# A change to a kernel

A Trainium2 kernel in raw Bass. Each change is traced through the code before it is run; then its result is given, and at the end why.

## The inputs

The reference program's inputs, by name, type and shape:

~~~text
x: float32 [16, 512, 256]
adj: float32 [16, 512, 512]
L0_gnn_W: float32 [256, 256]
L0_gnn_b: float32 [256]
L1_gnn_W1: float32 [256, 256]
L1_gnn_b1: float32 [256]
L1_gnn_W2: float32 [256, 256]
L1_gnn_b2: float32 [256]
L1_gnn_W3: float32 [256, 256]
L1_gnn_b3: float32 [256]
~~~

## The kernel

This version passes the check below. Parts that the changes do not touch are left out, as marked.

~~~python
from contextlib import ExitStack
import concourse.bass as bass
from concourse import mybir
ALU = mybir.AluOpType
ACT = mybir.ActivationFunctionType
F32 = mybir.dt.float32
F32R = mybir.dt.float32r
P = 128
RING = 3
DMA = 16
EPS = 1e-5
ONES = 2
H_ROW = 320
WARM = 18
SEAM = 64
def build(nc, xT, x, adjT, adj, w0, w1, w2, w3, b0, b1, b2, b3, out):
    NB = x.shape[0]
    T = x.shape[2]
    F = x.shape[3]
    KF = F // P
    N = T * P
    TURNS = (NB - 1) // RING
    assert NB == TURNS * RING + 1
    with ExitStack() as ctx:
        def sb(name, shape, dt):
            return ctx.enter_context(nc.sbuf_tensor(name, shape, dt))
        def sem(name):
            return ctx.enter_context(nc.semaphore(name))
        xT_raw = sb("xT_raw", [P, T, F], F32)
        x_raw = sb("x_raw", [P, T, F], F32)
        adj_raw = sb("adj_raw", [P, T, N], F32)
        adj_rows = sb("adj_rows", [P, T, N], F32)
        w_raw = sb("w_raw", [P, 4, KF, F], F32)
        b0_all = sb("b0_all", [P, F], F32)
        b3_all = sb("b3_all", [P, F], F32)
        b1_col = sb("b1_col", [P, KF], F32)
        b2_col = sb("b2_col", [P, KF], F32)
# ... lines 38 to 40 left out
        def pair(name, shape):
            return sb(name + "_hi", shape, F32R), sb(name + "_lo", shape, F32R)
        w_hi, w_lo = pair("w", [P, 4, KF, F])
        adj_hi, adj_lo = pair("adj", [P, RING, T, N])
        x1_hi, x1_lo = pair("x1", [P, T, F])
        s2_hi, s2_lo = pair("s2", [P, T, F])
        inv_rows = sb("inv_rows", [P, T], F32)
        std1 = sb("std1", [P, T], F32)
        xT_hi, xT_lo = pair("xT", [P, T, F])
        g_hi, g_lo = pair("g", [P, KF, N])
        x2_hi, x2_lo = pair("x2", [P, KF, N])
        x3_hi, x3_lo = pair("x3", [P, KF, N])
        s3_hi, s3_lo = pair("s3", [P, T, F])
        h_hi, h_lo = pair("h", [P, T, H_ROW])
        xb = sb("xb", [P, T, F], F32)
        v1 = sb("v1", [P, T, F], F32)
        x1 = sb("x1", [P, T, F], F32)
# ... lines 58 to 68 left out
        bank_b = [ctx.enter_context(nc.psum_tensor(f"bank_b{j}", [P, 512], F32)) for j in range(T)]
        bank_a = [ctx.enter_context(nc.psum_tensor(f"bank_a{j}", [P, 512], F32)) for j in range(T)]
        w_loaded = [sem(f"w{n}_loaded") for n in range(4)]
        b_loaded = [sem(f"b{n}_loaded") for n in range(4)]
        xT0_loaded = [sem(f"xT0_half{n}_loaded") for n in range(2)]
        xT_loaded = sem("xT_loaded")
        x_loaded = sem("x_loaded")
        adj_loaded = [sem(f"adj_half{n}_loaded") for n in range(2)]
        adj1_loaded = [sem(f"adj1_half{n}_loaded") for n in range(2)]
        adj0_even_split = sem("adj0_even_split")
        x1_loaded = sem("x1_loaded")
        rows_loaded = sem("rows_loaded")
        rows_ready = sem("rows_ready")
        inv_rows_ready = sem("inv_rows_ready")
        stored = sem("stored")
        eps_set = sem("eps_set")
        zeros_set = sem("zeros_set")
# ... lines 86 to 93 left out
        adj_split = sem("adj_split")
        xb_ready = sem("xb_ready")
        p0_done = sem("p0_done")
        p1_done = sem("p1_done")
        p2_done = sem("p2_done")
        p3_done = sem("p3_done")
        p4_done = sem("p4_done")
        p5_done = sem("p5_done")
        p6_done = sem("p6_done")
        p7_done = sem("p7_done")
        h_hi_ready = sem("h_hi_ready")
        h_split = sem("h_split")
        inv_ready = sem("inv_ready")
        v1_ready = sem("v1_ready")
# ... lines 108 to 113 left out
        x1_hi_ready = sem("x1_hi_ready")
        x1_split = sem("x1_split")
        g_hi_ready = sem("g_hi_ready")
        g_split = sem("g_split")
        x2_hi_ready = sem("x2_hi_ready")
        x2_split = sem("x2_split")
        s2_hi_ready = sem("s2_hi_ready")
        s2_split = sem("s2_split")
        x3_hi_ready = sem("x3_hi_ready")
# ... lines 123 to 130 left out
        y_ready = sem("y_ready")
        def at(batch, per, n):
            turn, r = batch
            return turn * (RING * per) + (r * per + n)
        def out_of(batch):
            return v1 if batch is LAST else y
        def before(batch, n=1):
            return batch[0], batch[1] - n
        def slot(batch):
            return batch[1] % RING
        FIRST, LAST = (0, 0), (TURNS - 1, RING)
        second = before(FIRST, -1)
        def three_passes(pe, acc, st, mv, start, stop):
            pe.matmul(acc, st[0], mv[0], start=start, stop=False)
            pe.matmul(acc, st[0], mv[1], start=False, stop=False)
            return pe.matmul(acc, st[1], mv[0], start=False, stop=stop)
        adj1_raw = adj_rows
        xT1_raw, x1_raw = y, v2
        s3_last_hi, s3_last_lo = h_hi[:, :, 0:F], h_lo[:, :, 0:F]
        block = ctx.enter_context(nc.Block())
        @block.sync
        def _(sp):
            sp.sem_inc(stored, DMA)
            def half_of(half, n):
                return slice(half * n // 2, (half + 1) * n // 2)
            sp.sem_inc(rows_ready, 2 * T)
            sp.dma_start(w_raw[:, 0, :, :], w0).then_inc(w_loaded[0], DMA)
            for half in range(2):
                tiles = half_of(half, T)
                sp.dma_start(xT_raw[:, tiles, :], xT[0, :, tiles, :]).then_inc(xT0_loaded[half], DMA)
            sp.wait_ge(adj_loaded[1], DMA)
            sp.dma_start(xT1_raw[:, :, :], xT[1]).then_inc(xT_loaded, DMA)
            for half in range(2):
                tiles = half_of(half, T)
                sp.dma_start(adj1_raw[:, tiles, :], adjT[1, :, tiles, :]).then_inc(adj1_loaded[half], DMA)
            sp.dma_start(w_raw[:, 1, :, :], w1).then_inc(w_loaded[1], DMA)
            sp.dma_start(x1_raw[:, :, :], x[1]).then_inc(x1_loaded, DMA)
            sp.dma_start(w_raw[:, 2, :, :], w2).then_inc(w_loaded[2], DMA)
            sp.dma_start(b1_col[:, :], b1).then_inc(b_loaded[1], DMA)
            sp.dma_start(b2_col[:, :], b2).then_inc(b_loaded[2], DMA)
            sp.dma_start(b3_all[:, :], b3.partition_broadcast(P)).then_inc(b_loaded[3], DMA)
            sp.dma_start(w_raw[:, 3, :, :], w3).then_inc(w_loaded[3], DMA)
            def load(i):
                for half in range(2):
                    tiles = half_of(half, T)
                    sp.wait_ge(adj_split, i * T + ((half + 1) * T // 2 - T))
                    sp.dma_start(adj_raw[:, tiles, :], adjT[i, :, tiles, :]).then_inc(adj_loaded[half], DMA)
                sp.wait_ge(xT_split, i * 2)
                sp.dma_start(xT_raw[:, :, :], xT[i]).then_inc(xT_loaded, DMA)
                sp.wait_ge(xb_ready, i * T)
                sp.dma_start(x_raw[:, :, :], x[i]).then_inc(x_loaded, DMA)
                sp.wait_ge(rows_ready, i * T)
                sp.dma_start(adj_rows[:, :, :], adj[i]).then_inc(rows_loaded, DMA)
            with sp.Fori(2, NB) as i:
                load(i)
                sp.wait_ge(y_ready, (i - 1) * T)
                sp.dma_start(out[i - 2], y[:, :, :]).then_inc(stored, DMA)
            sp.wait_ge(y_ready, (NB - 1) * T)
            sp.dma_start(out[NB - 2], y[:, :, :]).then_inc(stored, DMA)
            for j in range(T):
                sp.wait_ge(y_ready, (NB - 1) * T + j + 1)
                sp.dma_start(out[NB - 1, :, j, :], out_of(LAST)[:, j, :]).then_inc(stored, DMA)
            sp.wait_ge(stored, (1 + NB - 1 + T) * DMA)
        @block.tensor
        def _(pe):
            def xw_product(done, bank, st, n, ready):
                for j in range(T):
                    ready(j)
                    for k in range(KF):
                        mm = three_passes(pe, bank[j][:, 0:F], (st[0](k, j), st[1](k, j)),
                                          (w_hi[:, n, k, :], w_lo[:, n, k, :]), k == 0, k == KF - 1)
                    mm.then_inc(done, 1)
            def columns(t):
                return lambda k, j: t[:, k, j * P:(j + 1) * P]
            def seam(bank):
                pe.matmul(bank[:, 0:SEAM], zeros[:, 0:P], zeros[:, 0:SEAM], start=True, stop=True)
            def features(t):
                return lambda k, j: t[:, j, k * P:(k + 1) * P]
            def p0(nxt, reader, read, banks=bank_b):
                def ready(j):
                    if j % (T // 2) == 0:
                        pe.wait_ge(xT_split, at(nxt, 2, j // (T // 2) + 1))
                    if reader is not None:
                        pe.wait_ge(reader, at(read, T, j + 1))
                        if j == 0:
                            seam(banks[0])
                xw_product(p0_done, banks, (features(xT_hi), features(xT_lo)), 0, ready)
            def warm_up():
                pe.wait_ge(zeros_set, 1)
                for _ in range(WARM):
                    pe.matmul(bank_a[T - 1][:, 0:F], zeros[:, 0:P], zeros[:, :], start=True, stop=True)
            def p0_first():
                for j in range(T):
                    half = j // (T // 2)
                    pe.wait_ge(xT_hi_ready, half + 1)
                    for k in range(KF):
                        pe.matmul(bank_b[j][:, 0:F], features(xT_hi)(k, j), w_hi[:, 0, k, :], start=k == 0, stop=False)
                    pe.wait_ge(w0_split, 1)
                    for k in range(KF):
                        pe.matmul(bank_b[j][:, 0:F], features(xT_hi)(k, j), w_lo[:, 0, k, :], start=False, stop=False)
                    pe.wait_ge(xT_split, half + 1)
                    for k in range(KF):
                        mm = pe.matmul(bank_b[j][:, 0:F], features(xT_lo)(k, j), w_hi[:, 0, k, :],
                                       start=False, stop=k == KF - 1)
                    mm.then_inc(p0_done, 1)
            def p1_first(tiles):
                for k in range(T):
                    pe.wait_ge(h_split, max(k + 1, len(tiles)))
                    if k % 2 == 0:
                        pe.wait_ge(adj0_even_split, k // 2 + 1)
                    else:
                        pe.wait_ge(adj_split, k + 1)
                    for j in tiles:
                        cols = slice(j * P, (j + 1) * P)
                        mm = three_passes(pe, bank_b[j][:, 0:F + ONES],
                                          (adj_hi[:, 0, k, cols], adj_lo[:, 0, k, cols]),
                                          (h_hi[:, k, 0:F + ONES], h_lo[:, k, 0:F + ONES]), k == 0, k == T - 1)
                        if k == T - 1:
                            mm.then_inc(p1_done, 1)
            def p2_first():
                for k in range(T):
                    pe.wait_ge(x1_split, k + 1)
                    for f in range(KF):
                        cols = slice(f * P, (f + 1) * P)
                        mm = three_passes(pe, bank_a[2 + f][:, :], (x1_hi[:, k, cols], x1_lo[:, k, cols]),
                                          (adj_hi[:, 0, k, :], adj_lo[:, 0, k, :]), k == 0, k == T - 1)
                        if k == T - 1:
                            mm.then_inc(p2_done, 1)
            def p1(new, tiles=range(T)):
                pe.wait_ge(h_split, at(new, T, T))
                pe.wait_ge(adj_split, at(new, T, T))
                s = slot(new)
                width = F + ONES if new is second else F
                for j in tiles:
                    if new is second:
                        pe.wait_ge(v1_ready, j + 1)
                    cols = slice(j * P, (j + 1) * P)
                    for k in range(T):
                        mm = three_passes(pe, bank_b[j][:, 0:width],
                                          (adj_hi[:, s, k, cols], adj_lo[:, s, k, cols]),
                                          (h_hi[:, k, 0:width], h_lo[:, k, 0:width]), k == 0, k == T - 1)
                    mm.then_inc(p1_done, 1)
            def adj_product_T(batch, done, banks, st, split):
                s = slot(batch)
                for f in range(KF):
                    cols = slice(f * P, (f + 1) * P)
                    for k in range(T):
                        if f == 0:
                            pe.wait_ge(split, at(batch, T, k + 1))
                        mm = three_passes(pe, banks[f][:, :], (st[0][:, k, cols], st[1][:, k, cols]),
                                          (adj_hi[:, s, k, :], adj_lo[:, s, k, :]), k == 0, k == T - 1)
                    mm.then_inc(done, 1)
            def p2(new):
                adj_product_T(new, p2_done, bank_a[2:4], (x1_hi, x1_lo), x1_split)
            def p3(new):
                pe.wait_ge(g_split, at(new, KF, KF))
                for f in range(KF):
                    cols = slice(f * P, (f + 1) * P)
                    for k in range(KF):
                        mm = three_passes(pe, bank_a[f][:, :], (w_hi[:, 1, k, cols], w_lo[:, 1, k, cols]),
                                          (g_hi[:, k, :], g_lo[:, k, :]), k == 0, k == KF - 1)
                    mm.then_inc(p3_done, 1)
            def p4(old):
                pe.wait_ge(x2_split, at(old, KF, KF))
                xw_product(p4_done, bank_a, (columns(x2_hi), columns(x2_lo)), 2, lambda j: None)
            def p5(old):
                adj_product_T(old, p5_done, bank_a[0:2], (s2_hi, s2_lo), s2_split)
            def p6(old, reader, read):
                def ready(j):
                    pe.wait_ge(reader, at(read, T, j + 1))
                    if j == 0:
                        seam(bank_b[0])
                pe.wait_ge(x3_split, at(old, KF, KF))
                xw_product(p6_done, bank_b, (columns(x3_hi), columns(x3_lo)), 3, ready)
            def p6_last(old):
                for k in range(KF):
                    pe.wait_ge(x3_split, at(LAST, KF, k + 1))
                    for j in range(T):
                        cols = slice(j * P, (j + 1) * P)
                        if k == 0 and j < T // 2:
                            pe.wait_ge(v2_ready, at(old, T, j + 1))
                        mm = three_passes(pe, bank_b[j][:, 0:F], (x3_hi[:, k, cols], x3_lo[:, k, cols]),
                                          (w_hi[:, 3, k, :], w_lo[:, 3, k, :]), k == 0, k == KF - 1)
                        if k == KF - 1:
                            mm.then_inc(p6_done, 1)
            def p7(old, tiles=range(T), banks=bank_b):
                pe.wait_ge(s3_split, at(old, T, T))
                hi, lo = (s3_last_hi, s3_last_lo) if old is LAST else (s3_hi, s3_lo)
                s = slot(old)
                for j in tiles:
                    cols = slice(j * P, (j + 1) * P)
                    for k in range(T):
                        mm = three_passes(pe, banks[j][:, 0:F],
                                          (adj_hi[:, s, k, cols], adj_lo[:, s, k, cols]),
                                          (hi[:, k, :], lo[:, k, :]), k == 0, k == T - 1)
                    mm.then_inc(p7_done, 1)
            def step(new):
                old, nxt = before(new), before(new, -1)
                p5(old)
                p2(new)
                p6(old, v1_ready, new)
                p3(new)
                p7(old)
                p0(nxt, v2_ready, old)
                p4(new)
                p1(nxt)
            warm_up()
            pe.wait_ge(w0_hi_ready, 1)
            p0_first()
            pe.wait_ge(ones_set, 2 * T)
            p1_first(range(0, T // 2))
            p1_first(range(T // 2, T))
            p0(second, None, None, bank_a)
            p1(second, range(0, 1))
            p2_first()
            p1(second, range(1, 2))
            pe.wait_ge(w_split, 1)
            p3(FIRST)
            p1(second, range(2, 3))
            pe.wait_ge(w_split, 3)
            p4(FIRST)
# ... lines 352 to 370 left out
        def _(act):
            def copy_hi(dst, src):
                return act.activation(dst, src, ACT.Copy)
            def split_w(n):
                act.wait_ge(w_loaded[n], DMA)
                copy_hi(w_hi[:, n, :, :], w_raw[:, n, :, :]).then_inc(w_hi_ready, 1)
            def split_xT(nxt, half):
                tiles = slice(half * T // 2, (half + 1) * T // 2)
                if nxt is FIRST:
                    act.wait_ge(xT0_loaded[half], DMA)
                else:
                    act.wait_ge(xT_loaded, at(nxt, DMA, 0))
                    act.wait_ge(p0_done, at(nxt, T, 0))
                raw = xT1_raw if nxt is second else xT_raw
                copy_hi(xT_hi[:, tiles, :], raw[:, tiles, :]).then_inc(xT_hi_ready, 1)
            def split_adj(nxt, k):
                if k % (T // 2) == 0:
                    if nxt is FIRST:
                        act.wait_ge(adj_loaded[k // (T // 2)], DMA)
                    elif nxt is second:
                        act.wait_ge(adj1_loaded[k // (T // 2)], DMA)
                    else:
                        act.wait_ge(adj_loaded[k // (T // 2)], at(nxt, DMA, 0))
                raw = adj1_raw if nxt is second else adj_raw
                copy_hi(adj_hi[:, slot(nxt), k, :], raw[:, k, :]).then_inc(adj_hi_ready, 1)
            def row_sum(nxt, j):
                if j == 0:
                    act.wait_ge(rows_loaded, at(nxt, DMA, -DMA))
                act.activation(adj_rows[:, j, :], adj_rows[:, j, :], ACT.Copy,
                               accum_out=rows[:, j:j + 1]).then_inc(rows_ready, 1)
            def h(new, banks=bank_b, tiles=range(T)):
                for j in tiles:
                    act.wait_ge(p0_done, at(new, T, j + 1))
                    copy_hi(h_hi[:, j, 0:F], banks[j][:, 0:F]).then_inc(h_hi_ready, 1)
            def s2(old):
                for j in range(T):
                    act.wait_ge(p4_done, at(old, T, j + 1))
                    copy_hi(s2_hi[:, j, :], bank_a[j][:, 0:F]).then_inc(s2_hi_ready, 1)
            def s3(old):
                hi = s3_last_hi if old is LAST else s3_hi
                for j in range(T):
                    act.wait_ge(p6_done, at(old, T, j + 1))
                    copy_hi(hi[:, j, :], bank_b[j][:, 0:F]).then_inc(s3_hi_ready, 1)
            def std_1(new, j):
                act.wait_ge(moments1_ready, at(new, T, j + 1))
                act.activation(std1[:, j:j + 1], moments1[:, j, 1:2], ACT.Sqrt,
                               bias=eps_col[:, :]).then_inc(std1_ready, 1)
            def x1_split_hi(new, j):
                act.wait_ge(x1_ready, at(new, T, j + 1))
                copy_hi(x1_hi[:, j, :], x1[:, j, :]).then_inc(x1_hi_ready, 1)
            def norm1(new, ahead, turns=range(T + 1)):
                for j in turns:
                    if j < T:
                        std_1(new, j)
                    if j >= 1:
                        x1_split_hi(new, j - 1)
                        if ahead is not None:
                            split_adj(ahead, j - 1)
            def g(new, f):
                act.wait_ge(p2_done, at(new, KF, f + 1))
                copy_hi(g_hi[:, f, :], bank_a[2 + f][:, :]).then_inc(g_hi_ready, 1)
            def relu_split(done, batch, f, bias, hi, ready):
                act.wait_ge(done, at(batch, KF, f + 1))
                act.activation(hi[:, f, :], bank_a[f][:, :], ACT.Relu, bias=bias[:, f:f + 1])
                act.activation(bank_a[f][:, :], bank_a[f][:, :], ACT.Relu,
                               bias=bias[:, f:f + 1]).then_inc(ready, 1)
            def x2(new, f):
                if f == 0 and new is not FIRST:
                    act.wait_ge(x3_split, at(before(new), KF, KF))
                relu_split(p3_done, new, f, b1_col, x2_hi, x2_hi_ready)
            def x3(old, f):
                if f == 0:
                    act.wait_ge(x2_split, at(old, KF, KF))
                relu_split(p5_done, old, f, b2_col, x3_hi, x3_hi_ready)
            def norm2(old, tiles=range(T), nxt=None):
                for j in tiles:
                    act.wait_ge(moments2_ready, at(old, T, j + 1))
                    act.activation(std2[:, j:j + 1], moments2[:, j, 1:2], ACT.Sqrt,
                                   bias=eps_col[:, :]).then_inc(std2_ready, 1)
                    if nxt is not None:
                        row_sum(nxt, j)
# ... lines 452 to 464 left out
                    norm2(old, nxt=nxt)
                    h(nxt)
                    s2(new)
                    norm1(nxt, before(new, -2) if ahead else None)
            act.wait_ge(eps_set, 1)
            act.activation(sqrt_eps[:, :], eps_col[:, :], ACT.Sqrt)
            for half in range(2):
                tiles = slice(half * T // 2, (half + 1) * T // 2)
                act.dma_start(adj_raw[:, tiles, :], adjT[0, :, tiles, :]).then_inc(adj_loaded[half], DMA)
            act.dma_start(x_raw[:, :, :], x[0]).then_inc(x_loaded, DMA)
            act.dma_start(b0_all[:, :], b0.partition_broadcast(P)).then_inc(b_loaded[0], DMA)
            split_xT(FIRST, 0)
            split_xT(FIRST, 1)
            split_adj(FIRST, 0)
            h(FIRST, tiles=range(0, 1))
            split_adj(FIRST, 1)
            h(FIRST, tiles=range(1, 3))
            split_adj(FIRST, 2)
            h(FIRST, tiles=range(3, T))
            split_adj(FIRST, 3)
            split_xT(second, 0)
            split_xT(second, 1)
            norm1(FIRST, None, range(0, 1))
            for k in range(T):
                split_adj(second, k)
            norm1(FIRST, None, range(1, 2))
            h(second, bank_a)
            norm1(FIRST, None, range(2, 3))
            split_w(1)
            norm1(FIRST, None, range(3, T + 1))
            norm1(second, None, range(0, 1))
            g(FIRST, 0)
            g(FIRST, 1)
            split_w(2)
            split_w(3)
            act.wait_ge(b_loaded[1], DMA)
            act.wait_ge(b_loaded[2], DMA)
            x2(FIRST, 0)
            x2(FIRST, 1)
# ... lines 504 to 521 left out
        def _(dve):
            def sub_hi(lo, full, hi):
                return dve.tensor_tensor(lo, full, hi.bitcast(F32), ALU.subtract)
            def split_xT(nxt, half):
                tiles = slice(half * T // 2, (half + 1) * T // 2)
                dve.wait_ge(xT_hi_ready, at(nxt, 2, half + 1))
                raw = xT1_raw if nxt is second else xT_raw
                sub_hi(xT_lo[:, tiles, :], raw[:, tiles, :], xT_hi[:, tiles, :]).then_inc(xT_split, 1)
            def split_adj0(k):
                dve.wait_ge(adj_hi_ready, k + 1)
                sub_hi(adj_lo[:, 0, k, :], adj_raw[:, k, :], adj_hi[:, 0, k, :]).then_inc(adj_split, 2)
            def h(new, banks=bank_b, tiles=range(T)):
                for j in tiles:
                    dve.wait_ge(h_hi_ready, at(new, T, j + 1))
                    sub_hi(h_lo[:, j, 0:F], banks[j][:, 0:F], h_hi[:, j, 0:F]).then_inc(h_split, 1)
            def s2(old):
                for j in range(T):
                    dve.wait_ge(s2_hi_ready, at(old, T, j + 1))
                    sub_hi(s2_lo[:, j, :], bank_a[j][:, 0:F], s2_hi[:, j, :]).then_inc(s2_split, 1)
            def s3(old):
                hi, lo = (s3_last_hi, s3_last_lo) if old is LAST else (s3_hi, s3_lo)
                for j in range(T):
                    dve.wait_ge(s3_hi_ready, at(old, T, j + 1))
                    sub_hi(lo[:, j, :], bank_b[j][:, 0:F], hi[:, j, :]).then_inc(s3_split, 1)
            def norm1(new, turns=range(T + 2)):
                from_columns = new is FIRST or new is second
                for j in turns:
                    a, b, c = j, j - 1, j - 2
                    if a == 0 and not from_columns:
                        dve.wait_ge(rows_ready, at(new, T, T))
                        dve.reciprocal(inv_rows[:, :], rows[:, :]).then_inc(inv_rows_ready, 1)
                    if a < T:
                        dve.wait_ge(p1_done, at(new, T, a + 1))
                        if from_columns:
                            dve.reciprocal(inv_rows[:, a:a + 1], bank_b[a][:, F:F + 1]).then_inc(inv_ready, 1)
                    if 0 <= b < T:
                        dve.wait_ge(std1_ready, at(new, T, b + 1))
                        dve.reciprocal(rstd1[:, b:b + 1], std1[:, b:b + 1]).then_inc(rstd1_ready, 1)
                    if a < T:
                        dve.wait_ge(xb_ready, at(new, T, a + 1))
                        if from_columns:
                            dve.wait_ge(inv_ready, at(new, T, a + 1))
                        elif a == 0:
                            dve.wait_ge(inv_rows_ready, at(new, 1, -1))
                        dve.scalar_tensor_tensor(v1[:, a, :], bank_b[a][:, 0:F], inv_rows[:, a:a + 1], xb[:, a, :],
                                                 ALU.mult, ALU.add).then_inc(v1_ready, 1)
                    if 0 <= b < T:
                        if new is not FIRST:
                            dve.wait_ge(x1b_ready, at(new, T, b + 1 - T))
                        dve.wait_ge(rstd1_ready, at(new, T, b + 1))
                        dve.tensor_scalar(x1[:, b, :], v1[:, b, :], moments1[:, b, 0:1], rstd1[:, b:b + 1],
                                          ALU.subtract, ALU.mult).then_inc(x1_ready, 1)
                    if a < T:
                        dve.wait_ge(v1_ready, at(new, T, a + 1))
                        dve.bn_stats(stats1[:, a, :], v1[:, a, :]).then_inc(stats1_ready, 1)
                    if 0 <= c < T:
                        dve.wait_ge(x1_hi_ready, at(new, T, c + 1))
                        sub_hi(x1_lo[:, c, :], x1[:, c, :], x1_hi[:, c, :]).then_inc(x1_split, 1)
                    if a < T:
                        dve.wait_ge(eps_set, 1)
                        dve.wait_ge(stats1_ready, at(new, T, a + 1))
                        dve.bn_aggr(moments1[:, a, :], stats1[:, a, :]).then_inc(moments1_ready, 1)
            def g(new, f):
                dve.wait_ge(g_hi_ready, at(new, KF, f + 1))
                sub_hi(g_lo[:, f, :], bank_a[2 + f][:, :], g_hi[:, f, :]).then_inc(g_split, 1)
            def x2(new, f):
                dve.wait_ge(x2_hi_ready, at(new, KF, f + 1))
                sub_hi(x2_lo[:, f, :], bank_a[f][:, :], x2_hi[:, f, :]).then_inc(x2_split, 1)
            def x3(old, f):
                dve.wait_ge(x3_hi_ready, at(old, KF, f + 1))
                sub_hi(x3_lo[:, f, :], bank_a[f][:, :], x3_hi[:, f, :]).then_inc(x3_split, 1)
            def norm2(old, turns=range(T + 1), banks=bank_b):
                for j in turns:
                    a, b = j, j - 1
                    if a == 0:
                        dve.wait_ge(x1b_ready, at(old, T, T))
                    if a < T:
                        dve.wait_ge(p7_done, at(old, T, a + 1))
                        dve.tensor_tensor(v2[:, a, :], banks[a][:, 0:F], x1b[:, slot(old), a, :],
                                          ALU.add).then_inc(v2_ready, 1)
                    if b >= 0:
                        dve.wait_ge(std2_ready, at(old, T, b + 1))
                        dve.reciprocal(rstd2[:, b:b + 1], std2[:, b:b + 1]).then_inc(rstd2_ready, 1)
                    if a < T:
                        dve.wait_ge(v2_ready, at(old, T, a + 1))
                        dve.bn_stats(stats2[:, a, :], v2[:, a, :]).then_inc(stats2_ready, 1)
                    if b >= 0:
                        if b == 0 and old is not LAST:
                            dve.wait_ge(stored, at(old, DMA, DMA))
                        dve.wait_ge(rstd2_ready, at(old, T, b + 1))
                        dve.tensor_scalar(out_of(old)[:, b, :], v2[:, b, :], moments2[:, b, 0:1], rstd2[:, b:b + 1],
                                          ALU.subtract, ALU.mult).then_inc(y_ready, 1)
                    if a < T:
                        dve.wait_ge(eps_set, 1)
                        dve.wait_ge(stats2_ready, at(old, T, a + 1))
                        dve.bn_aggr(moments2[:, a, :], stats2[:, a, :]).then_inc(moments2_ready, 1)
# ... lines 618 to 636 left out
            dve.wait_ge(w_loaded[0], DMA)
            dve.tensor_copy(w_hi[:, 0, :, :], w_raw[:, 0, :, :]).then_inc(w0_hi_ready, 1)
            dve.wait_ge(w0_hi_ready, 1)
            sub_hi(w_lo[:, 0, :, :], w_raw[:, 0, :, :], w_hi[:, 0, :, :]).then_inc(w0_split, 1)
            split_xT(FIRST, 0)
            split_xT(FIRST, 1)
            h(FIRST, tiles=range(0, 2))
            split_adj0(1)
            h(FIRST, tiles=range(2, T))
            split_adj0(3)
            norm1(FIRST, range(0, 1))
            split_xT(second, 0)
            split_xT(second, 1)
            norm1(FIRST, range(1, 2))
            h(second, bank_a)
            norm1(FIRST, range(2, T + 2))
            norm1(second, range(0, 1))
            g(FIRST, 0)
            g(FIRST, 1)
            norm1(second, range(1, 2))
            x2(FIRST, 0)
            x2(FIRST, 1)
# ... lines 659 to 670 left out
            norm2(before(LAST), range(2, 3), bank_a)
            s3(LAST)
            norm2(before(LAST), range(3, T + 1), bank_a)
            norm2(LAST)
        @block.gpsimd
        def _(pool):
            def add_b0(batch):
                if batch is FIRST:
                    pool.wait_ge(x_loaded, DMA)
                elif batch is second:
                    pool.wait_ge(x1_loaded, DMA)
                else:
                    pool.wait_ge(x_loaded, at(batch, DMA, 0))
                raw = x1_raw if batch is second else x_raw
                for j in range(T):
                    if batch is not FIRST:
                        pool.wait_ge(v1_ready, at(batch, T, j + 1 - T))
                    pool.tensor_tensor(xb[:, j, :], raw[:, j, :], b0_all[:, :], ALU.add).then_inc(xb_ready, 1)
            def add_b3(batch):
                for j in range(T):
                    pool.wait_ge(x1_ready, at(batch, T, j + 1))
                    pool.tensor_tensor(x1b[:, slot(batch), j, :], x1[:, j, :], b3_all[:, :],
                                       ALU.add).then_inc(x1b_ready, 1)
            def split_w(n):
                pool.wait_ge(w_hi_ready, n)
                pool.tensor_tensor(w_lo[:, n, :, :], w_raw[:, n, :, :], w_hi[:, n, :, :].bitcast(F32),
                                   ALU.subtract).then_inc(w_split, 1)
            def split_adj(nxt):
                s = slot(nxt)
                raw = adj1_raw if nxt is second else adj_raw
                for k in range(T):
                    pool.wait_ge(adj_hi_ready, at(nxt, T, k + 1))
                    pool.tensor_tensor(adj_lo[:, s, k, :], raw[:, k, :], adj_hi[:, s, k, :].bitcast(F32),
                                       ALU.subtract).then_inc(adj_split, 1)
            def split_xT(nxt):
                for half in range(2):
                    tiles = slice(half * T // 2, (half + 1) * T // 2)
                    pool.wait_ge(xT_hi_ready, at(nxt, 2, half + 1))
                    pool.tensor_tensor(xT_lo[:, tiles, :], xT_raw[:, tiles, :], xT_hi[:, tiles, :].bitcast(F32),
                                       ALU.subtract).then_inc(xT_split, 1)
            def step(new):
                nxt = before(new, -1)
                pool.wait_ge(x1_split, at(new, T, T))
                split_adj(nxt)
                split_xT(nxt)
                add_b0(nxt)
                add_b3(new)
            for k in range(0, T, 2):
                pool.wait_ge(adj_hi_ready, k + 1)
                pool.tensor_tensor(adj_lo[:, 0, k, :], adj_raw[:, k, :], adj_hi[:, 0, k, :].bitcast(F32),
                                   ALU.subtract).then_inc(adj0_even_split, 1)
            pool.wait_ge(b_loaded[0], DMA)
            add_b0(FIRST)
            pool.wait_ge(adj_split, T)
            split_adj(second)
            add_b0(second)
            split_w(1)
            pool.wait_ge(b_loaded[3], DMA)
            add_b3(FIRST)
            split_w(2)
            split_w(3)
            pool.wait_ge(xT_split, 2 * 2)
            pool.wait_ge(adj_split, 2 * T)
            with pool.Fori(0, TURNS - 1) as turn:
                for r in range(1, RING + 1):
                    step((turn, r))
            for r in range(1, RING):
                step((TURNS - 1, r))
            add_b3(LAST)
def kernel(**inputs):
# ... lines 741 to 745 left out
    NB, N, F = x.shape
    T, KF = N // P, F // P
# ... lines 748 to 761 left out
    args = [nc.dram_tensor(k, a.shape, mybir.dt.from_np(a.dtype), kind="ExternalInput").ap()
            for k, a in arrays.items()]
    y = nc.dram_tensor("out_y", (NB, P, T, F), F32, kind="ExternalOutput").ap()
# ... lines 765 to 768 left out
~~~

## The check

Each version is built for the chip and then run in the instruction-level simulator with its race detector on. The run must end, and the outputs must be finite and agree with the reference within bounds. A version can fail by a data race, a semaphore race, a deadlock, NaN or inf, wrong values, a read of memory that it has not written, or a refusal by the build. The simulator fills memory that was never written with NaN and refuses most reads of bytes that still belong to an earlier tile.

## Change 1, to the kernel above

~~~diff
--- before.py
+++ after.py
@@ -76,6 +76,7 @@
         adj_loaded = [sem(f"adj_half{n}_loaded") for n in range(2)]
         adj1_loaded = [sem(f"adj1_half{n}_loaded") for n in range(2)]
         adj0_even_split = sem("adj0_even_split")
+        x1_first_split = sem("x1_first_split")
         x1_loaded = sem("x1_loaded")
         rows_loaded = sem("rows_loaded")
         rows_ready = sem("rows_ready")
@@ -146,6 +147,14 @@
             return pe.matmul(acc, st[1], mv[0], start=False, stop=stop)
         adj1_raw = adj_rows
         xT1_raw, x1_raw = y, v2
+        def bank_g(batch):
+            return bank_b[0:2] if batch is FIRST else bank_a[2:4]
+        def bank_x2(batch):
+            return bank_b[2:4] if batch is FIRST else bank_a[0:2]
+        def bank_s2(batch):
+            return bank_b if batch is FIRST else bank_a
+        def bank_v1(batch):
+            return bank_a if batch is second else bank_b
         s3_last_hi, s3_last_lo = h_hi[:, :, 0:F], h_lo[:, :, 0:F]
         block = ctx.enter_context(nc.Block())
         @block.sync
@@ -158,17 +167,21 @@
             for half in range(2):
                 tiles = half_of(half, T)
                 sp.dma_start(xT_raw[:, tiles, :], xT[0, :, tiles, :]).then_inc(xT0_loaded[half], DMA)
-            sp.wait_ge(adj_loaded[1], DMA)
+            for half in range(2):
+                tiles = half_of(half, T)
+                sp.dma_start(adj_raw[:, tiles, :], adjT[0, :, tiles, :]).then_inc(adj_loaded[half], DMA)
+            sp.dma_start(x_raw[:, :, :], x[0]).then_inc(x_loaded, DMA)
+            sp.dma_start(b0_all[:, :], b0.partition_broadcast(P)).then_inc(b_loaded[0], DMA)
             sp.dma_start(xT1_raw[:, :, :], xT[1]).then_inc(xT_loaded, DMA)
             for half in range(2):
                 tiles = half_of(half, T)
                 sp.dma_start(adj1_raw[:, tiles, :], adjT[1, :, tiles, :]).then_inc(adj1_loaded[half], DMA)
             sp.dma_start(w_raw[:, 1, :, :], w1).then_inc(w_loaded[1], DMA)
             sp.dma_start(x1_raw[:, :, :], x[1]).then_inc(x1_loaded, DMA)
+            sp.dma_start(b3_all[:, :], b3.partition_broadcast(P)).then_inc(b_loaded[3], DMA)
             sp.dma_start(w_raw[:, 2, :, :], w2).then_inc(w_loaded[2], DMA)
             sp.dma_start(b1_col[:, :], b1).then_inc(b_loaded[1], DMA)
             sp.dma_start(b2_col[:, :], b2).then_inc(b_loaded[2], DMA)
-            sp.dma_start(b3_all[:, :], b3.partition_broadcast(P)).then_inc(b_loaded[3], DMA)
             sp.dma_start(w_raw[:, 3, :, :], w3).then_inc(w_loaded[3], DMA)
             def load(i):
                 for half in range(2):
@@ -247,26 +260,31 @@
                                           (h_hi[:, k, 0:F + ONES], h_lo[:, k, 0:F + ONES]), k == 0, k == T - 1)
                         if k == T - 1:
                             mm.then_inc(p1_done, 1)
-            def p2_first():
-                for k in range(T):
-                    pe.wait_ge(x1_split, k + 1)
+            def p2_first(tiles):
+                for k in tiles:
+                    if k < T - 1:
+                        pe.wait_ge(x1_first_split, k + 1)
+                    else:
+                        pe.wait_ge(x1_split, T)
                     for f in range(KF):
                         cols = slice(f * P, (f + 1) * P)
-                        mm = three_passes(pe, bank_a[2 + f][:, :], (x1_hi[:, k, cols], x1_lo[:, k, cols]),
+                        mm = three_passes(pe, bank_g(FIRST)[f][:, :], (x1_hi[:, k, cols], x1_lo[:, k, cols]),
                                           (adj_hi[:, 0, k, :], adj_lo[:, 0, k, :]), k == 0, k == T - 1)
                         if k == T - 1:
                             mm.then_inc(p2_done, 1)
             def p1(new, tiles=range(T)):
-                pe.wait_ge(h_split, at(new, T, T))
-                pe.wait_ge(adj_split, at(new, T, T))
+                if new is not second:
+                    pe.wait_ge(h_split, at(new, T, T))
+                    pe.wait_ge(adj_split, at(new, T, T))
                 s = slot(new)
                 width = F + ONES if new is second else F
                 for j in tiles:
-                    if new is second:
-                        pe.wait_ge(v1_ready, j + 1)
                     cols = slice(j * P, (j + 1) * P)
                     for k in range(T):
-                        mm = three_passes(pe, bank_b[j][:, 0:width],
+                        if new is second and j == 0:
+                            pe.wait_ge(h_split, at(new, T, k + 1))
+                            pe.wait_ge(adj_split, at(new, T, k + 1))
+                        mm = three_passes(pe, bank_v1(new)[j][:, 0:width],
                                           (adj_hi[:, s, k, cols], adj_lo[:, s, k, cols]),
                                           (h_hi[:, k, 0:width], h_lo[:, k, 0:width]), k == 0, k == T - 1)
                     mm.then_inc(p1_done, 1)
@@ -287,12 +305,12 @@
                 for f in range(KF):
                     cols = slice(f * P, (f + 1) * P)
                     for k in range(KF):
-                        mm = three_passes(pe, bank_a[f][:, :], (w_hi[:, 1, k, cols], w_lo[:, 1, k, cols]),
+                        mm = three_passes(pe, bank_x2(new)[f][:, :], (w_hi[:, 1, k, cols], w_lo[:, 1, k, cols]),
                                           (g_hi[:, k, :], g_lo[:, k, :]), k == 0, k == KF - 1)
                     mm.then_inc(p3_done, 1)
             def p4(old):
                 pe.wait_ge(x2_split, at(old, KF, KF))
-                xw_product(p4_done, bank_a, (columns(x2_hi), columns(x2_lo)), 2, lambda j: None)
+                xw_product(p4_done, bank_s2(old), (columns(x2_hi), columns(x2_lo)), 2, lambda j: None)
             def p5(old):
                 adj_product_T(old, p5_done, bank_a[0:2], (s2_hi, s2_lo), s2_split)
             def p6(old, reader, read):
@@ -341,8 +359,9 @@
             p1_first(range(0, T // 2))
             p1_first(range(T // 2, T))
             p0(second, None, None, bank_a)
+            p2_first(range(0, 1))
             p1(second, range(0, 1))
-            p2_first()
+            p2_first(range(1, T))
             p1(second, range(1, 2))
             pe.wait_ge(w_split, 1)
             p3(FIRST)
@@ -405,7 +424,7 @@
             def s2(old):
                 for j in range(T):
                     act.wait_ge(p4_done, at(old, T, j + 1))
-                    copy_hi(s2_hi[:, j, :], bank_a[j][:, 0:F]).then_inc(s2_hi_ready, 1)
+                    copy_hi(s2_hi[:, j, :], bank_s2(old)[j][:, 0:F]).then_inc(s2_hi_ready, 1)
             def s3(old):
                 hi = s3_last_hi if old is LAST else s3_hi
                 for j in range(T):
@@ -428,20 +447,20 @@
                             split_adj(ahead, j - 1)
             def g(new, f):
                 act.wait_ge(p2_done, at(new, KF, f + 1))
-                copy_hi(g_hi[:, f, :], bank_a[2 + f][:, :]).then_inc(g_hi_ready, 1)
-            def relu_split(done, batch, f, bias, hi, ready):
+                copy_hi(g_hi[:, f, :], bank_g(new)[f][:, :]).then_inc(g_hi_ready, 1)
+            def relu_split(done, batch, f, bank, bias, hi, ready):
                 act.wait_ge(done, at(batch, KF, f + 1))
-                act.activation(hi[:, f, :], bank_a[f][:, :], ACT.Relu, bias=bias[:, f:f + 1])
-                act.activation(bank_a[f][:, :], bank_a[f][:, :], ACT.Relu,
+                act.activation(hi[:, f, :], bank[:, :], ACT.Relu, bias=bias[:, f:f + 1])
+                act.activation(bank[:, :], bank[:, :], ACT.Relu,
                                bias=bias[:, f:f + 1]).then_inc(ready, 1)
             def x2(new, f):
                 if f == 0 and new is not FIRST:
                     act.wait_ge(x3_split, at(before(new), KF, KF))
-                relu_split(p3_done, new, f, b1_col, x2_hi, x2_hi_ready)
+                relu_split(p3_done, new, f, bank_x2(new)[f], b1_col, x2_hi, x2_hi_ready)
             def x3(old, f):
                 if f == 0:
                     act.wait_ge(x2_split, at(old, KF, KF))
-                relu_split(p5_done, old, f, b2_col, x3_hi, x3_hi_ready)
+                relu_split(p5_done, old, f, bank_a[f], b2_col, x3_hi, x3_hi_ready)
             def norm2(old, tiles=range(T), nxt=None):
                 for j in tiles:
                     act.wait_ge(moments2_ready, at(old, T, j + 1))
@@ -468,11 +487,6 @@
                     norm1(nxt, before(new, -2) if ahead else None)
             act.wait_ge(eps_set, 1)
             act.activation(sqrt_eps[:, :], eps_col[:, :], ACT.Sqrt)
-            for half in range(2):
-                tiles = slice(half * T // 2, (half + 1) * T // 2)
-                act.dma_start(adj_raw[:, tiles, :], adjT[0, :, tiles, :]).then_inc(adj_loaded[half], DMA)
-            act.dma_start(x_raw[:, :, :], x[0]).then_inc(x_loaded, DMA)
-            act.dma_start(b0_all[:, :], b0.partition_broadcast(P)).then_inc(b_loaded[0], DMA)
             split_xT(FIRST, 0)
             split_xT(FIRST, 1)
             split_adj(FIRST, 0)
@@ -484,14 +498,21 @@
             split_adj(FIRST, 3)
             split_xT(second, 0)
             split_xT(second, 1)
-            norm1(FIRST, None, range(0, 1))
-            for k in range(T):
-                split_adj(second, k)
-            norm1(FIRST, None, range(1, 2))
-            h(second, bank_a)
-            norm1(FIRST, None, range(2, 3))
+            split_adj(second, 0)
+            std_1(FIRST, 0)
+            split_adj(second, 1)
+            split_adj(second, 2)
+            std_1(FIRST, 1)
+            split_adj(second, 3)
+            h(second, bank_a, range(0, 1))
+            x1_split_hi(FIRST, 0)
+            h(second, bank_a, range(1, T))
+            std_1(FIRST, 2)
+            x1_split_hi(FIRST, 1)
             split_w(1)
-            norm1(FIRST, None, range(3, T + 1))
+            std_1(FIRST, 3)
+            x1_split_hi(FIRST, 2)
+            x1_split_hi(FIRST, 3)
             norm1(second, None, range(0, 1))
             g(FIRST, 0)
             g(FIRST, 1)
@@ -537,7 +558,7 @@
             def s2(old):
                 for j in range(T):
                     dve.wait_ge(s2_hi_ready, at(old, T, j + 1))
-                    sub_hi(s2_lo[:, j, :], bank_a[j][:, 0:F], s2_hi[:, j, :]).then_inc(s2_split, 1)
+                    sub_hi(s2_lo[:, j, :], bank_s2(old)[j][:, 0:F], s2_hi[:, j, :]).then_inc(s2_split, 1)
             def s3(old):
                 hi, lo = (s3_last_hi, s3_last_lo) if old is LAST else (s3_hi, s3_lo)
                 for j in range(T):
@@ -553,7 +574,7 @@
                     if a < T:
                         dve.wait_ge(p1_done, at(new, T, a + 1))
                         if from_columns:
-                            dve.reciprocal(inv_rows[:, a:a + 1], bank_b[a][:, F:F + 1]).then_inc(inv_ready, 1)
+                            dve.reciprocal(inv_rows[:, a:a + 1], bank_v1(new)[a][:, F:F + 1]).then_inc(inv_ready, 1)
                     if 0 <= b < T:
                         dve.wait_ge(std1_ready, at(new, T, b + 1))
                         dve.reciprocal(rstd1[:, b:b + 1], std1[:, b:b + 1]).then_inc(rstd1_ready, 1)
@@ -563,7 +584,7 @@
                             dve.wait_ge(inv_ready, at(new, T, a + 1))
                         elif a == 0:
                             dve.wait_ge(inv_rows_ready, at(new, 1, -1))
-                        dve.scalar_tensor_tensor(v1[:, a, :], bank_b[a][:, 0:F], inv_rows[:, a:a + 1], xb[:, a, :],
+                        dve.scalar_tensor_tensor(v1[:, a, :], bank_v1(new)[a][:, 0:F], inv_rows[:, a:a + 1], xb[:, a, :],
                                                  ALU.mult, ALU.add).then_inc(v1_ready, 1)
                     if 0 <= b < T:
                         if new is not FIRST:
@@ -574,19 +595,19 @@
                     if a < T:
                         dve.wait_ge(v1_ready, at(new, T, a + 1))
                         dve.bn_stats(stats1[:, a, :], v1[:, a, :]).then_inc(stats1_ready, 1)
-                    if 0 <= c < T:
+                    if 0 <= c < T and (new is not FIRST or c == T - 1):
                         dve.wait_ge(x1_hi_ready, at(new, T, c + 1))
-                        sub_hi(x1_lo[:, c, :], x1[:, c, :], x1_hi[:, c, :]).then_inc(x1_split, 1)
+                        sub_hi(x1_lo[:, c, :], x1[:, c, :], x1_hi[:, c, :]).then_inc(x1_split, T if new is FIRST else 1)
                     if a < T:
                         dve.wait_ge(eps_set, 1)
                         dve.wait_ge(stats1_ready, at(new, T, a + 1))
                         dve.bn_aggr(moments1[:, a, :], stats1[:, a, :]).then_inc(moments1_ready, 1)
             def g(new, f):
                 dve.wait_ge(g_hi_ready, at(new, KF, f + 1))
-                sub_hi(g_lo[:, f, :], bank_a[2 + f][:, :], g_hi[:, f, :]).then_inc(g_split, 1)
+                sub_hi(g_lo[:, f, :], bank_g(new)[f][:, :], g_hi[:, f, :]).then_inc(g_split, 1)
             def x2(new, f):
                 dve.wait_ge(x2_hi_ready, at(new, KF, f + 1))
-                sub_hi(x2_lo[:, f, :], bank_a[f][:, :], x2_hi[:, f, :]).then_inc(x2_split, 1)
+                sub_hi(x2_lo[:, f, :], bank_x2(new)[f][:, :], x2_hi[:, f, :]).then_inc(x2_split, 1)
             def x3(old, f):
                 dve.wait_ge(x3_hi_ready, at(old, KF, f + 1))
                 sub_hi(x3_lo[:, f, :], bank_a[f][:, :], x3_hi[:, f, :]).then_inc(x3_split, 1)
@@ -644,12 +665,11 @@
             split_adj0(1)
             h(FIRST, tiles=range(2, T))
             split_adj0(3)
-            norm1(FIRST, range(0, 1))
             split_xT(second, 0)
             split_xT(second, 1)
-            norm1(FIRST, range(1, 2))
+            norm1(FIRST, range(0, 3))
             h(second, bank_a)
-            norm1(FIRST, range(2, T + 2))
+            norm1(FIRST, range(3, T + 2))
             norm1(second, range(0, 1))
             g(FIRST, 0)
             g(FIRST, 1)
@@ -674,7 +694,7 @@
             norm2(LAST)
         @block.gpsimd
         def _(pool):
-            def add_b0(batch):
+            def add_b0(batch, tiles=range(T)):
                 if batch is FIRST:
                     pool.wait_ge(x_loaded, DMA)
                 elif batch is second:
@@ -682,12 +702,12 @@
                 else:
                     pool.wait_ge(x_loaded, at(batch, DMA, 0))
                 raw = x1_raw if batch is second else x_raw
-                for j in range(T):
+                for j in tiles:
                     if batch is not FIRST:
                         pool.wait_ge(v1_ready, at(batch, T, j + 1 - T))
                     pool.tensor_tensor(xb[:, j, :], raw[:, j, :], b0_all[:, :], ALU.add).then_inc(xb_ready, 1)
-            def add_b3(batch):
-                for j in range(T):
+            def add_b3(batch, tiles=range(T)):
+                for j in tiles:
                     pool.wait_ge(x1_ready, at(batch, T, j + 1))
                     pool.tensor_tensor(x1b[:, slot(batch), j, :], x1[:, j, :], b3_all[:, :],
                                        ALU.add).then_inc(x1b_ready, 1)
@@ -695,10 +715,14 @@
                 pool.wait_ge(w_hi_ready, n)
                 pool.tensor_tensor(w_lo[:, n, :, :], w_raw[:, n, :, :], w_hi[:, n, :, :].bitcast(F32),
                                    ALU.subtract).then_inc(w_split, 1)
-            def split_adj(nxt):
+            def split_x1_first(j):
+                pool.wait_ge(x1_hi_ready, j + 1)
+                pool.tensor_tensor(x1_lo[:, j, :], x1[:, j, :], x1_hi[:, j, :].bitcast(F32),
+                                   ALU.subtract).then_inc(x1_first_split, 1)
+            def split_adj(nxt, tiles=range(T)):
                 s = slot(nxt)
                 raw = adj1_raw if nxt is second else adj_raw
-                for k in range(T):
+                for k in tiles:
                     pool.wait_ge(adj_hi_ready, at(nxt, T, k + 1))
                     pool.tensor_tensor(adj_lo[:, s, k, :], raw[:, k, :], adj_hi[:, s, k, :].bitcast(F32),
                                        ALU.subtract).then_inc(adj_split, 1)
@@ -722,12 +746,18 @@
             pool.wait_ge(b_loaded[0], DMA)
             add_b0(FIRST)
             pool.wait_ge(adj_split, T)
-            split_adj(second)
-            add_b0(second)
+            split_adj(second, range(0, 3))
+            split_x1_first(0)
+            split_adj(second, range(3, T))
+            split_x1_first(1)
+            add_b0(second, range(0, 1))
+            split_x1_first(2)
             split_w(1)
+            add_b0(second, range(1, T))
             pool.wait_ge(b_loaded[3], DMA)
-            add_b3(FIRST)
+            add_b3(FIRST, range(0, 2))
             split_w(2)
+            add_b3(FIRST, range(2, T))
             split_w(3)
             pool.wait_ge(xT_split, 2 * 2)
             pool.wait_ge(adj_split, 2 * T)
~~~

### Trace

1. Hunks in order.
 - A new semaphore `x1_first_split` is added.
 - `bank_g`, `bank_x2`, `bank_s2` and `bank_v1` move FIRST's g, x2 and s2 to `bank_b[0:2]`, `bank_b[2:4]` and `bank_b`, and second's p1 to `bank_a`.
 - SP takes over the batch-0 loads of `adj_raw`, `x_raw` and `b0_all`. Its wait on `adj_loaded[1]` goes, and the `b3` load moves up.
 - `p2_first` takes tiles and waits `x1_first_split` for k<3 and `x1_split` for k=3.
 - `p1` drops `v1_ready` for second and waits per k at j=0.
 - p3, p4, g, x2, s2 and norm1 take the new bank helpers.
 - PE runs `p2_first(0)` ahead of p1(second, 0).
 - ACT and DVE start-up are reordered. DVE skips `x1_lo` of FIRST for c=0..2 and adds T at c=3.
 - Pool splits x1 tiles 0..2 and interleaves add_b0, add_b3 and split_w.

2. Shapes: `bank_a[2:4]` for KF and `bank_a[j]` for T, with eight 2 KiB banks, give T=4 and KF=2, so F=256 and N=512. `at(second, 4, n)` = 4+n. One extra semaphore joins the list, and no buffer grows.

3. Does moving the loads to SP lose an order? The destinations `adj_raw`, `x_raw` and `b0_all` are first written here, and their semaphores are the same ones. The removed `sp.wait_ge(adj_loaded[1], DMA)` held back only the load into `xT1_raw` (= y) and the loads behind it on SP, and nothing uses the destinations of those start-up loads earlier in the printed lines. Readers still wait `xT_loaded` 16, `adj1_loaded` 16 and `x1_loaded` 16. Batch 2's adj reload waits `adj_split` 6, then 8, which implies batch 0's load was consumed. The rows reload into `adj_rows` comes after the `adj_split` 8 wait, when pool has finished reading `adj1_raw`. Intact.

4. `p2_first(range(0,1))` writes `bank_b[0]` and `bank_b[1]` with start. Has DVE finished FIRST's p1 results there? PE waits `x1_first_split` 1. Pool gives it after `x1_hi_ready` 1, ACT gives that after `x1_ready` 1, and DVE gives that with x1[0] in turn 1. In turn 1 the code issues `v1[:, 1, :]` from `bank_b[1]` before `tensor_scalar(x1[:, 0, :]`. VectorE's queue is strict FIFO, as the Trainium skill's PSUM page states. Does that make x1[0]'s completion cover v1[1]'s? The kernel's counting already needs ordered increments on one engine. In `relu_split` the first activation, which writes `hi`, carries no increment and is published only by the second one's. The same rule covers this read, so bank 1 is free, and bank 0 was read a turn earlier.

5. Who writes `x1_lo` before each read? For k=0..2, `split_x1_first(k)` waits `x1_hi_ready` k+1 and increments by 1. PE waits 1, 2, 3. For k=3, DVE turn 5 (c=3) waits `x1_hi_ready` 4 and adds 4. PE waits `x1_split` 4. Second's increments then run 5..8, matching `at(second, T, c+1)`. Pool's operands are all SBUF, in the form its other splits use.

6. x1 reuse: second's x1[b] waits `x1b_ready` b+1. On Pool, `split_x1_first(b)` precedes `add_b3` of tile b for b=0..2, so its read is over. Tile 3 is read by DVE itself, after ACT's copy of it is known done through `x1_hi_ready` 4. `x1_hi` for second is written only after g(FIRST) in ACT's order, hence after `p2_done` 2.

7. p1(second) in `bank_a`: p0(second) filled `bank_a[j]`, and h(second) reads it on ACT then DVE. For j=0, k=0 the wait is `h_split` 5, so `bank_a[0]` is drained. By k=3 the waits are `h_split` 8 and `adj_split` 8. Thus j=1, 2, 3 find their banks drained without further waits. The dropped `v1_ready` wait protected `bank_b[j]`, no longer the target. The columns used are 258 of 512, and `F:F+1` is read from the same bank through `bank_v1`.

8. g and x2 banks: p3(FIRST) writes `bank_b[2:4]` after `g_split` 2. DVE's g(FIRST) comes after all of norm1(FIRST), so v1[2] and v1[3] have been read. p4(FIRST) overwrites all four `bank_b` after `x2_split` 2. That follows the g reads, the in-place Relu and both x2 subtractions.

9. Next comes the first loop step. p5(FIRST) writes `bank_a[0:2]`. These hold p1(second) tiles 0 and 1. DVE runs `norm1(second, range(0,1))` and `range(1,2)` before x2(FIRST), and p4 waited `x2_split` 2, so both reads are past. p2(second) writes `bank_a[2]` after `x1_split` 5. That increment is in turn 2, after v1[2]. Is `bank_a[3]` touched too soon? f=1 comes only after f=0 has waited up to 8, which is after v1[3]. p6 refills `bank_b` with s2(FIRST) drained, since p5 waited `s2_split` 1..4.

10. Deadlock walk.
 - ACT: split_adj 0, std_1(0), split_adj 1 and 2, std_1(1), split_adj 3, h(0), x1_hi(0), h(1..3), std_1(2).
 - DVE turns 0..2 need `std1_ready` 1 and 2 only, both ahead of ACT's h.
 - DVE then does h(second). Turn 3 needs `std1_ready` 3, whose moments came from turn 2. Turn 4 needs 4, whose moments came from turn 3. Turn 5 needs x1_hi(3), fed by turn 4.
 - PE's p0(second) needs `xT_split` 3 and 4, which DVE issues before norm1.
 - p2_first(0) needs Pool's split_adj 0..2, which needs `adj_hi_ready` 7, ahead of h on ACT. No cycle.

11. Later Pool: add_b0(second, 0) waits `v1_ready` 1, split_w(1) waits `w_hi_ready` 1, and add_b0(second, 1..3) waits 2, 3, 4. add_b3(FIRST) tiles 0 and 1 are done before split_w(2), which waits on ACT after g(FIRST). g needs `p2_done`, so x1_first 3 and `x1_split` 4, neither later on Pool. norm1(second, 0) needs `xb_ready` 5, already issued. norm1(second, 1) needs `xb_ready` 6 and `x1b_ready` 1, both before split_w(2). PE's `w_split` 3 needs x1b tiles 2 and 3, whose x1 is long ready. The chain drains. v2 (= `x1_raw`) is rewritten only after `x1b_ready` 4, which follows all add_b0(second).

12. Partly left out: kernel. The start-up calls of s2(FIRST) and the rest of norm1(second) are unprinted. They go through the changed helpers, and `is second` already selected paths there. In the loop, tuples are fresh, so p1, p2 and p4 keep their old banks and waits.

13. The forecast is a pass. The riskiest new access is `p2_first(0)` starting in `bank_b[1]` right after DVE reads v1[1]. It is closed by `pe.wait_ge(x1_first_split, k + 1)` through x1[0], issued behind that read. A bank race is the residual risk.

Verdict before the run: it passes the check (chance of passing: 87 in 100).

### Result

The version passed the check. It also gave the right result on a Trainium2 chip.

## Why change 1 passed

A near version failed with a data race:

~~~text
PsumBankConflict: PSUM bank conflict (core 0): Activation READ(bank_a0) and the earlier PE WRITE(bank_a0) both use PSUM bank 4, partitions 0-31, and nothing orders them: the earlier instruction is PE instruction #108 and engine Activation is only synchronized with PE instructions through #96.
Prior Instruction I-271 :  PE Matmult out=[dt.float32@bank_a0_set+256:[[512, 128], [1, 256]]] in=[dt.float32r@w_hi_set+256:[[2048, 128], [1, 256]], dt.float32r@xT_lo_set+640:[[1024, 128], [1, 128]]] start_tensor_calc=False stop_tensor_calc=True tile_size=(128, 128) tile_position=(0, 0)  update:S[p0_done]++1
[cut]
~~~

From that version to this one (the hunks that bear on the fault; 9 others are left out):

~~~diff
--- before.py
+++ after.py
@@ -148,5 +148,12 @@
         adj1_raw = adj_rows
         xT1_raw, x1_raw = y, v2
-        bank_h1 = [bank_a[j % 2][:, F * (j // 2):F * (j // 2 + 1)] for j in range(T)]
+        def bank_g(batch):
+            return bank_b[0:2] if batch is FIRST else bank_a[2:4]
+        def bank_x2(batch):
+            return bank_b[2:4] if batch is FIRST else bank_a[0:2]
+        def bank_s2(batch):
+            return bank_b if batch is FIRST else bank_a
+        def bank_v1(batch):
+            return bank_a if batch is second else bank_b
         s3_last_hi, s3_last_lo = h_hi[:, :, 0:F], h_lo[:, :, 0:F]
         block = ctx.enter_context(nc.Block())
@@ -262,5 +269,5 @@
                     for f in range(KF):
                         cols = slice(f * P, (f + 1) * P)
-                        mm = three_passes(pe, bank_a[2 + f][:, :], (x1_hi[:, k, cols], x1_lo[:, k, cols]),
+                        mm = three_passes(pe, bank_g(FIRST)[f][:, :], (x1_hi[:, k, cols], x1_lo[:, k, cols]),
                                           (adj_hi[:, 0, k, :], adj_lo[:, 0, k, :]), k == 0, k == T - 1)
                         if k == T - 1:
@@ -354,5 +359,5 @@
             p1_first(range(0, T // 2))
             p1_first(range(T // 2, T))
-            p0(second, None, None, bank_h1)
+            p0(second, None, None, bank_a)
             p2_first(range(0, 1))
             p1(second, range(0, 1))
@@ -500,7 +505,7 @@
             std_1(FIRST, 1)
             split_adj(second, 3)
-            h(second, bank_h1, range(0, 1))
+            h(second, bank_a, range(0, 1))
             x1_split_hi(FIRST, 0)
-            h(second, bank_h1, range(1, T))
+            h(second, bank_a, range(1, T))
             std_1(FIRST, 2)
             x1_split_hi(FIRST, 1)
@@ -664,5 +669,5 @@
             split_xT(second, 1)
             norm1(FIRST, range(0, 3))
-            h(second, bank_h1)
+            h(second, bank_a)
             norm1(FIRST, range(3, T + 2))
             norm1(second, range(0, 1))
~~~

The weak place is `p0(second, None, None, bank_a)`. With no reader it waits only on `xT_split`, for its input, and never for a bank to be drained, so PE may start the next tile while ACT copies out the previous one. What keeps it right is one whole bank per tile: ACT reads `bank_a[j]` after `p0_done` 4+j+1, and PE's next write to that bank is p1(second), behind `h_split`.

The near version used `bank_h1 = [bank_a[j % 2][:, F * (j // 2):F * (j // 2 + 1)] for j in range(T)]`, so tiles 0 and 2 shared `bank_a0`. The message's write fits tile 2, k=1: output +256, `xT_lo` +640 = 512+128, and `p0_done`. Counting matmuls, 18 warm-up + 24 + 48 + 6 gives #96, the end of tile 0; twelve more give #108, the end of tile 2. The ACT read is likely `h(second, bank_h1, range(0, 1))`, whose wait of 5 covers only tile 0. The columns differ, yet the message and the Trainium skill's PSUM page both count by bank and partitions.

Four banks for h leave none in `bank_a` for the early `p2_first(range(0, 1))`, whose `x1_first_split` 1 does not show tiles 2 and 3 drained; `bank_g(FIRST)` puts it in `bank_b[0:2]`.

The trace in hindsight. The forecast was right. Step 7 decided most: it takes each h tile in its own `bank_a[j]` and shows the banks drained before p1(second). It did not set ACT's tile-0 read against PE's later p0 tiles, the conflict of the near version; `bank_a[j]` answers that. Step 4 closes `bank_b[1]` through x1[0], issued behind v1[1]. The pass settles for the checker the cross-engine order in steps 4 and 9. Step 12 and the first loop step in step 9 rested on left-out start-up lines, which the run covers. The correct chip run shows a right result there, without proving each order.

To carry over. When a matmul sequence that waits for no reader spreads its tiles over PSUM, check that no later tile shares a bank and partitions with one another engine is still reading; disjoint columns do not separate them.
